# A change to a kernel

A Trainium2 kernel in raw Bass. Each change is traced through the code before it is run; then its result is given, and at the end why.

## The inputs

From the reference program:

~~~python
kernel_name = 'mk_xattn_ffn_d2_seqx_r8_9b0760'
~~~

The reference program's inputs, by name, type and shape:

~~~text
x: float32 [2, 512, 128]
ctx_1024: float32 [2, 77, 128]
L0_xattn_Wq: float32 [32, 128]
L0_xattn_bq: float32 [32]
L0_xattn_Wk: float32 [32, 128]
L0_xattn_bk: float32 [32]
L0_xattn_Wv: float32 [128, 128]
L0_xattn_bv: float32 [128]
L0_ffn_gate_w: float32 [8, 128]
L0_ffn_w1: float32 [8, 128, 128]
L0_ffn_b1: float32 [8, 128]
L0_ffn_w2: float32 [8, 128, 128]
L0_ffn_b2: float32 [8, 128]
L0_ffn_w3: float32 [8, 128, 128]
L0_ffn_b3: float32 [8, 128]
L0_ffn_sw1: float32 [128, 128]
L0_ffn_sb1: float32 [128]
L0_ffn_sw2: float32 [128, 128]
L0_ffn_sb2: float32 [128]
L0_ffn_sw3: float32 [128, 128]
L0_ffn_sb3: float32 [128]
L1_xattn_Wq: float32 [128, 128]
L1_xattn_bq: float32 [128]
L1_xattn_Wk: float32 [128, 128]
L1_xattn_bk: float32 [128]
L1_xattn_Wv: float32 [128, 128]
L1_xattn_bv: float32 [128]
L1_xattn_Wo: float32 [128, 128]
L1_xattn_bo: float32 [128]
L1_ffn_w_router: float32 [8, 128]
L1_ffn_w_gate: float32 [256, 128]
L1_ffn_w_down: float32 [8, 128, 256]
~~~

## The kernel

This version passes the check below. Parts that the changes do not touch are left out, as marked.

~~~python
from contextlib import ExitStack
import concourse.bass as bass
from concourse import mybir
F32 = mybir.dt.float32
BF16 = mybir.dt.bfloat16
U32 = mybir.dt.uint32
ALU = mybir.AluOpType
ACT = mybir.ActivationFunctionType
B, S, D = 2, 512, 128
KEYS = 77
P = 128
TILES = B * S // P
PER_BATCH = S // P
QK = 32
E = 8
INTER = 128
HIDDEN = 256
HEADS, HD = 16, 8
TOPK = 32
GROUPS = 4
HG = HEADS // GROUPS
GK = HG * KEYS
CAPACITY = float(-(-(B * S * 5) // (E * 4)))
EPS = 1e-5
TAKEN = -3.0e38
EARLY = [("ident", 128), ("ctxT", B * KEYS), ("wk0", QK), ("wq0", 2 * QK), ("wv0", D), ("bq0", 1), ("bk0", 1),
# ... lines 27 to 29 left out
NBIAS = 2 * E * INTER + 2 * INTER
# ... lines 31 to 38 left out
def build(nc, early_d, late_d, x_d, rows_d, w1_d, w3_d, w2_d, sw13_d, sw2_d, b2_d, wd_d, out_d):
    ctx = ExitStack()
    with ctx:
        def sb(name, shape, dt=F32):
            return ctx.enter_context(nc.sbuf_tensor(name, shape, dt))
        def psum(name, cols=512):
            return ctx.enter_context(nc.psum_tensor(name, [128, cols], F32))
# ... lines 46 to 58 left out
        w1 = sb("w1", [D, E * INTER])
        w3 = sb("w3", [D, E * INTER])
        w2 = sb("w2", [INTER, E * D])
        sw13 = sb("shared_w13", [D, 2 * INTER])
        sw2 = sb("shared_w2", [INTER, D])
# ... lines 64 to 68 left out
        bias3 = sb("bias3", [3, NBIAS], BF16)
        ones3 = sb("ones3", [3, P], BF16)
        eps_t = sb("eps_t", [128, 1])
        half_t = sb("half_t", [128, 1])
        k0 = sb("k0", [2 * QK, KEYS])
        v0 = sb("v0", [KEYS, B, D])
        qsel_bias = sb("qsel_bias", [2 * QK, TILES])
        k1 = sb("k1", [D, B, KEYS])
        kbd = sb("kbd", [D, B, HEADS, KEYS])
        v1 = sb("v1", [KEYS, B, HEADS, HD + 1])
# ... lines 79 to 84 left out
        xT = [sb(f"xT{k}", [D, P]) for k in range(4)]
        q0 = sb("q0", [2 * QK, P])
        th0 = sb("th0", [KEYS, P])
        sg0 = sb("sg0", [KEYS, P])
# ... lines 89 to 99 left out
        act0 = sb("act0", [P, E + 1, INTER])
        lin0 = sb("lin0", [P, E + 1, INTER])
        g0 = sb("g0", [P, E + 1, INTER])
        g0T = sb("g0T", [INTER, E + 1, P])
        qT1 = sb("qT1", [D, P])
        sw = [sb(f"scores{g}", [P, 2, GK]) for g in range(GROUPS)]
        top1 = sb("top1", [P, HEADS, 8])
        topr = sb("topr", [P, HEADS, 8])
# ... lines 108 to 110 left out
        pT = [sb(f"pT{n}", [KEYS, HG * P]) for n in range(2)]
# ... lines 112 to 134 left out
        R1 = psum("R1")
# ... lines 136 to 154 left out
        q0_mm, q0_act, z0_mm, tanh0, sigm0, o0_mm, x_attn0 = (
            sem(n) for n in ("q0_mm", "q0_act", "z0_mm", "tanh0", "sigm0", "o0_mm", "x_attn0"))
# ... lines 157 to 160 left out
        h1_mm, h3_mm, h1_act, h3_act, g0_lin, g0_set, g0T_mm, g0T_act = (
            sem(n) for n in ("h1_mm", "h3_mm", "h1_act", "h3_act", "g0_lin", "g0_set", "g0T_mm", "g0T_act"))
        y0_mm, x_moe0, x_bo = (sem(n) for n in ("y0_mm", "x_moe0", "x_bo"))
        q1_mm, q1_act, s1_mm, s1_act = (sem(n) for n in ("q1_mm", "q1_act", "s1_mm", "s1_act"))
        step, best_found = sem("step"), sem("best_found")
# ... lines 166 to 173 left out
        y1_mm, y1_act, y1_mul, y1_s4, y1_s2, y1_s1, xo_set = (
            sem(n) for n in ("y1_mm", "y1_act", "y1_mul", "y1_s4", "y1_s2", "y1_s1", "xo_set"))
        FIRST, LAST = 2, TILES - 3
        def real(t):
            return not isinstance(t, int) or 0 <= t < TILES
        def pass_when(eng, s, value):
            eng.wait_ge(s, value)
            if not isinstance(value, int):
# ... lines 182 to 191 left out
        def _(sp):
# ... lines 193 to 197 left out
            sp.dma_start(w3[:], w3_d).then_inc(w13_in, 16)
# ... lines 199 to 203 left out
            sp.dma_start(bias3[:], bias_dram).then_inc(bias_in, 16)
# ... lines 205 to 216 left out
        @block.tensor
        def _(pe):
            pe.wait_ge(early_in, 16)
            for b in range(B):
                cb = ctxT[:, b * KEYS:(b + 1) * KEYS]
                nc.tensor.matmul(R0[b * QK:(b + 1) * QK, 0:KEYS], e("wk0"), cb, start=True, stop=True)
                last = nc.tensor.matmul(R1[0:KEYS, b * D:(b + 1) * D], cb, e("wv0"), start=True, stop=True)
            last.then_inc(kv_mm, 1)
            def later_keys():
                pe.wait_ge(late_in, 16)
                nc.tensor.matmul(W[0][:, 0:B * KEYS], l("wk1"), ctxT, start=True, stop=True)
                for b in range(B):
                    last = nc.tensor.matmul(W[1][0:KEYS, b * D:(b + 1) * D], ctxT[:, b * KEYS:(b + 1) * KEYS],
                                            l("wv1"), start=True, stop=True)
                last.then_inc(kv_mm, 1)
            def turn_xn(k, t):
                pe.wait_ge(ln_done[k], t + 1)
                nc.tensor.transpose(xT_ps[k], xn[k][:], ident).then_inc(xT_mm[k], 1)
            def attn0_q(t):
                pe.wait_ge(xT_in[0], t + 1)
                nc.tensor.matmul(pA[0:2 * QK, 128:256], e("wq0"), xT[0][:], start=True, stop=True).then_inc(q0_mm, 1)
            def attn0_z(t):
                pe.wait_ge(q0_act, t + 1)
                if isinstance(t, int):
                    pe.wait_ge(kv_act, 2)
                nc.tensor.matmul(pA[0:KEYS, 256:384], k0[:], q0[:], start=True, stop=True).then_inc(z0_mm, 1)
            def attn0_o(t):
                if isinstance(t, int):
                    pe.wait_ge(kv_dve, 1)
                pe.wait_ge(sigm0, t + 1)
                nc.tensor.matmul(pA[:, 384:512], sg0[:], v0[:, t // PER_BATCH, :],
                                 start=True, stop=True).then_inc(o0_mm, 1)
            def route(k, t):
# ... lines 250 to 278 stand in the diff
                nc.tensor.matmul(R0[:, 0:256], xT[1][:], sw13[:], start=False, stop=True).then_inc(h1_mm, 1)
            def hidden(t):
                if not real(t + 3):
                    pe.wait_ge(y1_act, 2 * t)
                nc.tensor.matmul(R0[:, 256:512], xT[3][:], l("wg"), start=True, stop=True).then_inc(hid_mm, 1)
            def turn_c0(t):
                pe.wait_ge(c0_set, t + 1)
                nc.tensor.transpose(c0T_ps, c0[:], ident).then_inc(c0T_mm, 1)
            def turn_g(j, t):
                bank = (R1, R0, R1)[j]
                pe.wait_ge(g0_set, 3 * t + j + 1)
                if j == 0:
                    pe.wait_ge(h3_act, 3 * t + 2)
                elif j == 1:
                    pe.wait_ge(h3_act, 3 * t + 3)
                    pe.wait_ge(h1_act, 3 * t + 3)
                    if real(t - 3):
                        pe.wait_ge(hid_act, t - 2)
                else:
                    pe.wait_ge(g0T_act, 3 * t + 1)
                for n in range(4 if j < 2 else 1):
                    last = nc.tensor.transpose(bank[:, n * 128:(n + 1) * 128], g0[:, 4 * j + n, :], ident)
                last.then_inc(g0T_mm, 1)
            def turn_hidden(t):
# ... lines 303 to 305 left out
                for n in range(2):
                    last = nc.tensor.transpose(R1[:, 256 + n * 128:384 + n * 128], hid[:, n * 128:(n + 1) * 128],
                                               ident)
                last.then_inc(hidT_mm, 1)
            def moe0_out(t):
                if isinstance(t, int):
# ... lines 312 to 326 left out
            def moe1_out(n, t):
# ... lines 328 to 331 left out
                for k in range(2):
                    last = nc.tensor.matmul((R0, R1)[n][:], hidT[:, k, :], wd[:, k, n * 512:(n + 1) * 512],
                                            start=(k == 0), stop=(k == 1))
                last.then_inc(y1_mm, 1)
            def queries1(t):
                pe.wait_ge(xT_in[2], t + 1)
                nc.tensor.matmul(pB[:, 384:512], l("wq1"), xT[2][:], start=True, stop=True).then_inc(q1_mm, 1)
            def scores(g, t):
                bank = (R0, R1)[g % 2]
                if isinstance(t, int):
                    pe.wait_ge(kv_pool, 2)
                if g == 0:
                    pe.wait_ge(q1_act, t + 1)
                if g < 2:
                    if real(t - 3):
                        pe.wait_ge(y1_act, 2 * (t - 3) + g + 1)
                    pe.wait_ge(g0T_act, 3 * t + 3)
                else:
                    pe.wait_ge(s1_act, GROUPS * t + g - 1)
                nc.tensor.matmul(bank[:, 0:GK], qT1[:],
                                 kbd[:, t // PER_BATCH, g * HG:(g + 1) * HG, :].rearrange("p h k -> p (h k)"),
                                 start=True, stop=True).then_inc(s1_mm, 1)
            def turn_weights(g, t):
                n = GROUPS * t + g
                pe.wait_ge(weights_set, n + 1)
                if not (isinstance(t, int) and n < 2):
                    pe.wait_ge(pT_act, n - 1)
                for h in range(HG):
                    last = nc.tensor.transpose(W[g % 2][0:KEYS, h * P:(h + 1) * P], pw[:, h * KEYS:(h + 1) * KEYS],
                                               ident)
                last.then_inc(pT_mm, 1)
            def weigh_values(g, t):
                if isinstance(t, int):
# ... lines 365 to 368 left out
                for h in range(HG):
                    last = nc.tensor.matmul(pv_out[:, g * HG + h, :], pT[g % 2][:, h * P:(h + 1) * P],
                                            v1[:, t // PER_BATCH, g * HG + h, :], start=True, stop=True)
                last.then_inc(pv_mm, 1)
            def turn_cx(t):
                if not (isinstance(t, int) and t == 0):
                    pe.wait_ge(keep_set, t)
                pe.wait_ge(cx_set, t + 1)
                nc.tensor.transpose(pD[:, 0:128], cx[:].rearrange("p h d -> p (h d)"), ident).then_inc(cxT_mm, 1)
            def project1(t):
                pe.wait_ge(cxT_act, t + 1)
                nc.tensor.matmul(pD[:, 128:256], cxT[:], l("wo1"), start=True, stop=True).then_inc(o1_mm, 1)
            def body(i):
                a, b, c, d, m = i + 2, i + 1, i, i - 1, i - 2
                if isinstance(i, int) and i == -1:
                    later_keys()
# ... lines 385 to 395 stand in the diff
                    shared(b)
                if real(m):
# ... lines 398 to 435 stand in the diff
                    weigh_values(1, c)
# ... lines 437 to 455 stand in the diff
            iterations(pe, body)
        @block.vector
        def _(dve):
            nc.vector.memset(eps_t[:], EPS).then_inc(consts_set, 1)
            nc.vector.memset(half_t[:], -0.5).then_inc(consts_set, 1)
            nc.vector.memset(ones3[:], 1.0).then_inc(consts_set, 1)
            nc.vector.memset(c0[:, E:E + 1], 1.0).then_inc(consts_set, 1)
            nc.vector.memset(v1[:, :, :, HD:HD + 1], 1.0).then_inc(consts_set, 1)
            def values0():
                dve.wait_ge(kv_mm, 1)
                dve.wait_ge(rows_in, 16)
                nc.vector.tensor_tensor(v0[:], R1[0:KEYS, 0:B * D].rearrange("p (b d) -> p b d", b=B),
                                        bv0[0:KEYS].unsqueeze(1).to_broadcast([KEYS, B, D]),
                                        ALU.add).then_inc(kv_dve, 1)
# ... lines 470 to 478 left out
                                        ALU.subtract).then_inc(bias_split, 1)
                dve.wait_ge(bias_split, 4)
                nc.vector.tensor_copy(bias_hml[:, 2], bias_rest[:, 1]).then_inc(bias_split, 1)
            def values1():
                dve.wait_ge(kv_mm, 2)
                for b in range(B):
                    nc.vector.tensor_tensor(v1[:, b, :, 0:HD],
                                            W[1][0:KEYS, b * D:(b + 1) * D].rearrange("p (h d) -> p h d", h=HEADS),
                                            bv1[0:KEYS].rearrange("p (h d) -> p h d", h=HEADS),
                                            ALU.add).then_inc(kv_dve, 1)
            def stats(k, t):
                if k == 0:
                    if isinstance(t, int):
                        dve.wait_ge(x0_in if t == 0 else x_in, 16)
# ... lines 493 to 498 stand in the diff
                dve.wait_ge(ln_rstd[k], t + 1)
                nc.vector.tensor_scalar(xn[k][:], x[:, t, :], lnmv[k][:, 0:1], lnrs[k][:], ALU.subtract,
                                        ALU.mult).then_inc(ln_done[k], 1)
            def add_to_x(t, ready, product, done):
                dve.wait_ge(ready, t + 1)
                nc.vector.tensor_tensor(x[:, t, :], x[:, t, :], product, ALU.add).then_inc(done, 1)
# ... lines 505 to 510 stand in the diff
                                        ALU.subtract).then_inc(rt_log[k], 1)
# ... lines 512 to 627 stand in the diff
            act.wait_ge(kv_mm, 1)
            for b in range(B):
                part = slice(b * QK, (b + 1) * QK)
                nc.scalar.activation(k0[part], R0[part, 0:KEYS], ACT.Identity,
                                     bias=e("bk0")[part]).then_inc(kv_act, 1)
            nc.scalar.activation(qsel_bias[:], e("sel")[0:2 * QK], ACT.Identity,
                                 scale=e("bq0")[0:2 * QK]).then_inc(kv_act, 1)
            def keys1():
                act.wait_ge(kv_mm, 2)
                nc.scalar.activation(k1[:].rearrange("p b k -> p (b k)"), W[0][:, 0:B * KEYS], ACT.Identity,
                                     bias=l("bk1")).then_inc(kv_act, 1)
            def xT_copy(k, t):
                act.wait_ge(xT_mm[k], t + 1)
                nc.scalar.activation(xT[k][:], xT_ps[k], ACT.Identity).then_inc(xT_in[k], 1)
            def attn0_q(t):
                if isinstance(t, int):
                    act.wait_ge(kv_act, 3)
                pass_when(act, q0_mm, t + 1)
                nc.scalar.activation(q0[:], pA[0:2 * QK, 128:256], ACT.Identity, scale=e("sel")[0:2 * QK, t:t + 1]
                                     if isinstance(t, int) else e("sel")[0:2 * QK, bass.ds(t, 1)],
                                     bias=qsel_bias[:, t:t + 1] if isinstance(t, int) else qsel_bias[:, bass.ds(t, 1)]
                                     ).then_inc(q0_act, 1)
            def attn0_tanh(t):
                act.wait_ge(z0_mm, t + 1)
                nc.scalar.activation(th0[:], pA[0:KEYS, 256:384], ACT.Tanh, scale=0.5 * QK ** -0.5).then_inc(tanh0, 1)
            def route_exp(k, t):
                act.wait_ge(rt_log[k], t + 1)
                nc.scalar.activation(gexp[k][:], glog[k][:], ACT.Exp, accum_out=gsum[k][:]).then_inc(rt_exp[k], 1)
            def expert_act(j, t):
                act.wait_ge(h1_mm, 3 * t + j + 1)
                if j == 2 and real(t - 3):
                    act.wait_ge(hid_mm, t - 2)
# ... lines 660 to 671 stand in the diff
            def c0T_copy(t):
                act.wait_ge(c0T_mm, t + 1)
                nc.scalar.activation(c0T[:], c0T_ps, ACT.Identity).then_inc(c0T_act, 1)
            def gT_copy(j, t):
                act.wait_ge(g0T_mm, 3 * t + j + 1)
                if j == 2 and real(t - 3):
                    act.wait_ge(hidT_mm, t - 2)
                n = 4 if j < 2 else 1
                nc.scalar.activation(g0T[:, 4 * j:4 * j + n, :].rearrange("p e t -> p (e t)"),
                                     (R1, R0, R1)[j][:, 0:n * 128], ACT.Identity).then_inc(g0T_act, 1)
            def hidT_copy(t):
                act.wait_ge(hidT_mm, t + 1)
                nc.scalar.activation(hidT[:].rearrange("p k t -> p (k t)"), R1[:, 256:512],
                                     ACT.Identity).then_inc(hidT_act, 1)
            def y1_copy(n, t):
                act.wait_ge(y1_mm, 2 * t + n + 1)
                nc.scalar.activation(y1[:, n * 512:(n + 1) * 512], (R0, R1)[n][:], ACT.Identity).then_inc(y1_act, 1)
            def q1_copy(t):
                act.wait_ge(q1_mm, t + 1)
                nc.scalar.activation(qT1[:], pB[:, 384:512], ACT.Identity, bias=l("bq1")).then_inc(q1_act, 1)
            def scores_copy(g, t):
                act.wait_ge(s1_mm, GROUPS * t + g + 1)
                if not (isinstance(t, int) and t == 0):
                    act.wait_ge(exps, GROUPS * (t - 1) + g + 1)
                nc.scalar.activation(sw[g][:, 0, :], (R0, R1)[g % 2][:, 0:GK], ACT.Identity,
                                     scale=HD ** -0.5).then_inc(s1_act, 1)
            def weights_exp(g, t):
                act.wait_ge(less_max, GROUPS * t + g + 1)
                if not (isinstance(t, int) and t == 0 and g == 0):
                    act.wait_ge(weights_set, GROUPS * t + g)
                for h in range(HG):
                    cols = slice(h * KEYS, (h + 1) * KEYS)
                    last = nc.scalar.activation(ex[:, :, cols], sw[g][:, :, cols], ACT.Exp,
                                                bias=peak[:, g * HG + h:g * HG + h + 1])
                last.then_inc(exps, 1)
            def pT_copy(g, t):
                act.wait_ge(pT_mm, GROUPS * t + g + 1)
                nc.scalar.activation(pT[g % 2][:], W[g % 2][0:KEYS, :], ACT.Identity).then_inc(pT_act, 1)
            def cxT_copy(t):
                act.wait_ge(cxT_mm, t + 1)
                nc.scalar.activation(cxT[:], pD[:, 0:128], ACT.Identity).then_inc(cxT_act, 1)
            def body(i):
# ... lines 714 to 746 stand in the diff
                if real(d):
                    xT_copy(3, d)
                if real(c):
                    weights_exp(1, c)
                if real(a):
                    attn0_tanh(a)
                if real(m):
                    y1_copy(0, m)
                    y1_copy(1, m)
                if real(c):
                    pT_copy(1, c)
                if real(d):
                    route_exp(1, d)
# ... lines 760 to 779 stand in the diff
            def spread_keys():
                pool.wait_ge(kv_act, 4)
                for b in range(B):
                    nc.gpsimd.tensor_tensor(kbd[:, b], k1[:, b, :].unsqueeze(1).to_broadcast([D, HEADS, KEYS]),
                                            l("headmask").unsqueeze(2).to_broadcast([D, HEADS, KEYS]),
                                            ALU.mult).then_inc(kv_pool, 1)
            def rstd(k, t):
                pool.wait_ge(ln_mv[k], t + 1)
                nc.gpsimd.tensor_tensor(lnve[k][:], lnmv[k][:, 1:2], eps_t[:], ALU.add).then_inc(ln_ve[k], 1)
                pool.wait_ge(ln_ve[k], t + 1)
                nc.gpsimd.tensor_tensor(lnrs[k][:], lnve[k][:], half_t[:], ALU.pow).then_inc(ln_rstd[k], 1)
            def attn0_sigmoid(t):
                pass_when(pool, tanh0, t + 1)
                nc.gpsimd.tensor_scalar(sg0[:], th0[:], 0.5, 0.5, ALU.mult, ALU.add).then_inc(sigm0, 1)
            def route_mask(k, t):
                pass_when(pool, rt_idx[k], t + 1)
                nc.gpsimd.tensor_copy(gidf[k][:], gidx[k][:, 0:2]).then_inc(rt_idf[k], 1)
                pass_when(pool, rt_idf[k], t + 1)
                for n in range(2):
                    nc.gpsimd.tensor_scalar(gone[k][:, n], e("iota"), gidf[k][:, n:n + 1], None,
                                            ALU.is_equal).then_inc(rt_one[k], 1)
                pool.wait_ge(rt_one[k], 2 * t + 2)
                nc.gpsimd.tensor_tensor(gmask[k][:], gone[k][:, 0], gone[k][:, 1], ALU.add).then_inc(rt_mask[k], 1)
# ... lines 803 to 809 left out
            def gate_experts(j, t):
                pool.wait_ge(h1_act, 3 * t + j + 1)
                pool.wait_ge(h3_act, 3 * t + j + 1)
                if j == 2:
                    nc.gpsimd.tensor_tensor(g0[:, E], act0[:, E], lin0[:, E], ALU.mult).then_inc(g0_set, 1)
                    return
                part = slice(4 * j, 4 * j + 4)
                nc.gpsimd.tensor_tensor(lin0[:, part], lin0[:, part], act0[:, part], ALU.mult).then_inc(g0_lin, 1)
                pool.wait_ge(g0_lin, 2 * t + j + 1)
                nc.gpsimd.tensor_tensor(g0[:, part], lin0[:, part],
                                        c0[:, part].unsqueeze(2).to_broadcast([P, 4, INTER]),
                                        ALU.mult).then_inc(g0_set, 1)
            def add_bo(t):
                pass_when(pool, ln_done[2], t + 1)
                nc.gpsimd.tensor_tensor(x[:, t, :], x[:, t, :], bo, ALU.add).then_inc(x_bo, 1)
            def less_maximum(g, t):
                pass_when(pool, best_found, HEADS * t + HG * (g + 1))
                nc.gpsimd.tensor_scalar(peak[:, g * HG:(g + 1) * HG], top1[:, g * HG:(g + 1) * HG, 0], -1.0, None,
                                        ALU.mult).then_inc(less_max, 1)
            def keep_best(g, t):
                pool.wait_ge(exps, GROUPS * t + g + 1)
                nc.gpsimd.tensor_tensor(pw[:], ex[:, 0], ex[:, 1], ALU.subtract).then_inc(weights_set, 1)
            def count_kept(t):
                pool.wait_ge(cnt_mm, t + 1)
                nc.gpsimd.tensor_tensor(kept_before[:], kept_before[:], gmask[1][:], ALU.add).then_inc(kept_add, 1)
            def moe1_scale(t):
                pool.wait_ge(c1_set, t + 1)
                pool.wait_ge(y1_act, 2 * t + 2)
                nc.gpsimd.tensor_tensor(y1c[:].rearrange("p (e d) -> p e d", e=E), y1[:].rearrange("p (e d) -> p e d", e=E),
                                        c1[:].unsqueeze(2).to_broadcast([P, E, D]), ALU.mult).then_inc(y1_mul, 1)
            def moe1_add(t):
                pool.wait_ge(y1_mul, t + 1)
                nc.gpsimd.tensor_tensor(s4[:], y1c[:, 0:4 * D], y1c[:, 4 * D:], ALU.add).then_inc(y1_s4, 1)
                pool.wait_ge(y1_s4, t + 1)
                nc.gpsimd.tensor_tensor(s2[:], s4[:, 0:2 * D], s4[:, 2 * D:], ALU.add).then_inc(y1_s2, 1)
                pool.wait_ge(y1_s2, t + 1)
                nc.gpsimd.tensor_tensor(s1[:], s2[:, 0:D], s2[:, D:], ALU.add).then_inc(y1_s1, 1)
                pass_when(pool, y1_s1, t + 1)
                pass_when(pool, stored, 16 * (t + 1))
                nc.gpsimd.tensor_tensor(xo[:], s1[:], x[:, t, :], ALU.add).then_inc(xo_set, 1)
            nc.gpsimd.memset(kept_before[:], 0.0).then_inc(kept_add, 1)
            nc.gpsimd.memset(xo[:], 0.0).then_inc(stored, 16)
            def body(i):
                a, b, c, d, m = i + 2, i + 1, i, i - 1, i - 2
                if isinstance(i, int) and i == -2:
                    pool.wait_ge(consts_set, 5)
                if isinstance(i, int) and i == -1:
# ... lines 857 to 878 stand in the diff
                    less_maximum(1, c)
                    keep_best(1, c)
                if real(b):
# ... lines 882 to 903 stand in the diff
    import concourse.bacc as bacc
    from concourse.bass_utils import run_bass_kernel_spmd
    a = {k: np.asarray(v) for k, v in inputs.items()}
    f = np.float32
    def pad(v):
        v = v.reshape(-1, 1) if v.ndim == 1 else v
        return np.concatenate([v, np.zeros((128 - v.shape[0], v.shape[1]), f)]) if v.shape[0] < 128 else v
    batch_rows = np.repeat(np.eye(B, dtype=f), QK, axis=0)
    early = {
        "ident": np.eye(128, dtype=f),
        "ctxT": a["ctx_1024"].reshape(B * KEYS, D).T,
        "wk0": a["L0_xattn_Wk"].T,
        "wq0": np.concatenate([a["L0_xattn_Wq"].T] * 2, axis=1),
# ... lines 917 to 938 left out
    arrays = {
# ... lines 940 to 943 left out
        "w1": a["L0_ffn_w1"].transpose(1, 0, 2).reshape(D, E * INTER),
        "w3": a["L0_ffn_w3"].transpose(1, 0, 2).reshape(D, E * INTER),
        "w2": a["L0_ffn_w2"].transpose(1, 0, 2).reshape(INTER, E * D),
# ... lines 947 to 961 left out
~~~

## The check

Each version is built for the chip and then run in the instruction-level simulator with its race detector on. The run must end, and the outputs must be finite and agree with the reference within bounds. A version can fail by a data race, a semaphore race, a deadlock, NaN or inf, wrong values, a read of memory that it has not written, or a refusal by the build. The simulator fills memory that was never written with NaN and refuses most reads of bytes that still belong to an earlier tile.

## Change 1, to the kernel above

~~~diff
--- before.py
+++ after.py
@@ -250,29 +250,31 @@
                 pe.wait_ge(xT_in[k * 2 + 1], t + 1)
                 nc.tensor.matmul(logits[k], xT[k * 2 + 1][:], e("gate") if k == 0 else l("router"),
                                  start=True, stop=True).then_inc(rt_mm[k], 1)
-            def experts(j, t):
+            def experts_h1(j, t):
                 if isinstance(t, int):
                     pe.wait_ge(w13_in, 48)
                     pe.wait_ge(bias_in, 16)
                     pe.wait_ge(consts_set, 5)
-                cols = slice(j * 512, (j + 1) * 512)
                 if j == 1:
                     pe.wait_ge(h1_act, 3 * t + 1)
                 elif isinstance(t, int) and t == 0:
                     pe.wait_ge(kv_act, 2)
                 else:
                     pe.wait_ge(s1_act, GROUPS * t - 1)
+                cols = slice(j * 512, (j + 1) * 512)
                 nc.tensor.matmul(R0[:], ones3[:], bias3[:, cols], start=True, stop=False)
                 nc.tensor.matmul(R0[:], xT[1][:], w1[:, cols], start=False, stop=True).then_inc(h1_mm, 1)
+            def experts_h3(j, t):
                 if j == 1:
                     pe.wait_ge(h3_act, 3 * t + 1)
                 elif isinstance(t, int) and t == 0:
                     pe.wait_ge(kv_dve, 1)
                 else:
                     pe.wait_ge(s1_act, GROUPS * t)
-                nc.tensor.matmul(R1[:], ones3[:], bias3[:, E * INTER + j * 512:E * INTER + (j + 1) * 512],
-                                 start=True, stop=False)
-                nc.tensor.matmul(R1[:], xT[1][:], w3[:, cols], start=False, stop=True).then_inc(h3_mm, 1)
+                cols = slice(E * INTER + j * 512, E * INTER + (j + 1) * 512)
+                nc.tensor.matmul(R1[:], ones3[:], bias3[:, cols], start=True, stop=False)
+                nc.tensor.matmul(R1[:], xT[1][:], w3[:, j * 512:(j + 1) * 512],
+                                 start=False, stop=True).then_inc(h3_mm, 1)
             def shared(t):
                 pe.wait_ge(h1_act, 3 * t + 2)
                 nc.tensor.matmul(R0[:, 0:256], ones3[:], bias3[:, 2 * E * INTER:], start=True, stop=False)
@@ -385,11 +387,13 @@
                 if real(c):
                     scores(3, c)
                 if real(b):
-                    experts(0, b)
+                    experts_h1(0, b)
+                    experts_h3(0, b)
                 if real(d):
                     turn_weights(3, d)
                 if real(b):
-                    experts(1, b)
+                    experts_h1(1, b)
+                    experts_h3(1, b)
                 if real(d):
                     weigh_values(3, d)
                 if real(b):
@@ -398,38 +402,39 @@
                     hidden(m)
                 if real(b):
                     turn_c0(b)
+                    turn_g(0, b)
                 if real(d):
                     turn_cx(d)
                 if real(b):
-                    turn_g(0, b)
-                if real(d):
-                    project1(d)
-                if real(b):
                     turn_g(1, b)
-                    turn_g(2, b)
                 if real(m):
                     turn_hidden(m)
+                if real(b):
+                    turn_g(2, b)
+                if real(d):
+                    project1(d)
                 if real(c):
                     turn_weights(0, c)
                 if real(b):
                     moe0_out(b)
+                if real(a):
+                    turn_xn(0, a)
                 if real(c):
                     weigh_values(0, c)
-                if real(a):
-                    turn_xn(0, a)
-                    attn0_q(a)
-                if real(d):
-                    turn_xn(3, d)
                 if real(m):
                     moe1_out(0, m)
                 if real(a):
-                    attn0_z(a)
-                if real(d):
-                    route(1, d)
+                    attn0_q(a)
                 if real(m):
                     moe1_out(1, m)
+                if real(d):
+                    turn_xn(3, d)
+                if real(a):
+                    attn0_z(a)
                 if real(c):
                     turn_weights(1, c)
+                if real(d):
+                    route(1, d)
                 if real(a):
                     attn0_o(a)
                 if real(c):
@@ -437,19 +442,17 @@
                 if real(b):
                     turn_xn(2, b)
                     queries1(b)
+                    scores(0, b)
+                if real(a):
+                    turn_xn(1, a)
+                if real(b):
+                    scores(1, b)
+                if real(a):
+                    route(0, a)
                 if real(d):
                     counts(d)
-                if real(b):
-                    scores(0, b)
-                if real(a):
-                    turn_xn(1, a)
                 if real(c):
                     turn_weights(2, c)
-                if real(b):
-                    scores(1, b)
-                if real(a):
-                    route(0, a)
-                if real(c):
                     weigh_values(2, c)
                 if real(b):
                     scores(2, b)
@@ -493,6 +496,7 @@
                 else:
                     pass_when(dve, (x_attn0, x_moe0, x_attn1)[k - 1], t + 1)
                 nc.vector.bn_stats(lnst[k][:], x[:, t, :]).then_inc(ln_stats[k], 1)
+            def moments(k, t):
                 pass_when(dve, ln_stats[k], t + 1)
                 nc.vector.bn_aggr(lnmv[k][:], lnst[k][:]).then_inc(ln_mv[k], 1)
             def normalise(k, t):
@@ -505,6 +509,7 @@
             def route_best(k, t):
                 pass_when(dve, rt_mm[k], t + 1)
                 nc.vector.max(gmax[k][:], logits[k]).then_inc(rt_max[k], 1)
+            def route_index(k, t):
                 pass_when(dve, rt_max[k], t + 1)
                 nc.vector.max_index(gidx[k][:], gmax[k][:], logits[k]).then_inc(rt_idx[k], 1)
                 nc.vector.tensor_scalar(glog[k][:], logits[k], gmax[k][:, 0:1], None,
@@ -512,116 +517,170 @@
             def route_rec(k, t):
                 dve.wait_ge(rt_exp[k], t + 1)
                 nc.vector.reciprocal(grec[k][:], gsum[k][:]).then_inc(rt_rec[k], 1)
-            def find_best(pair, half, t):
+            def find_best(n32, t):
+                pair, r = n32 // 4, n32 % 4
                 g = pair // 2
-                if pair == 0 and half == 0:
+                if n32 == 0:
                     if not (isinstance(t, int) and t == 0):
                         pass_when(dve, best_found, HEADS * t)
                     dve.sem_clear(step)
-                if pair % 2 == 0 and half == 0:
+                if pair % 2 == 0 and r == 0:
                     pass_when(dve, s1_act, GROUPS * t + g + 1)
                 heads = (2 * pair, 2 * pair + 1)
-                for r in (0, 1) if half == 0 else (2, 3):
-                    n = (pair * 4 + r) * 4 - 2 * pair
-                    for j, h in enumerate(heads):
-                        cols = slice((h % HG) * KEYS, (h % HG + 1) * KEYS)
-                        if r > 0:
-                            dve.wait_ge(step, n + j - 1)
-                        nc.vector.max((topr if r else top1)[:, h, :], sw[g][:, 1 if r else 0, cols]).then_inc(step, 1)
-                    for j, h in enumerate(heads):
-                        cols = slice((h % HG) * KEYS, (h % HG + 1) * KEYS)
-                        dve.wait_ge(step, n + 1 + j)
-                        nc.vector.match_replace(sw[g][:, 1, cols], in_to_replace=(topr if r else top1)[:, h, :],
-                                                in_values=sw[g][:, 1 if r else 0, cols],
-                                                imm_value=TAKEN).then_inc(step if r < 3 else best_found, 1)
-            def context(t):
+                n = (pair * 4 + r) * 4 - 2 * pair
+                for j, h in enumerate(heads):
+                    cols = slice((h % HG) * KEYS, (h % HG + 1) * KEYS)
+                    if r > 0:
+                        dve.wait_ge(step, n + j - 1)
+                    nc.vector.max((topr if r else top1)[:, h, :], sw[g][:, 1 if r else 0, cols]).then_inc(step, 1)
+                for j, h in enumerate(heads):
+                    cols = slice((h % HG) * KEYS, (h % HG + 1) * KEYS)
+                    dve.wait_ge(step, n + 1 + j)
+                    nc.vector.match_replace(sw[g][:, 1, cols], in_to_replace=(topr if r else top1)[:, h, :],
+                                            in_values=sw[g][:, 1 if r else 0, cols],
+                                            imm_value=TAKEN).then_inc(step if r < 3 else best_found, 1)
+            def weight_sums(t):
                 dve.wait_ge(pv_mm, GROUPS * (t + 1))
                 nc.vector.reciprocal(rden[:], pv_out[:, :, HD]).then_inc(den_rec, 1)
+            def context(t):
                 dve.wait_ge(den_rec, t + 1)
                 nc.vector.tensor_tensor(cx[:], pv_out[:, :, 0:HD], rden[:].unsqueeze(2).to_broadcast([P, HEADS, HD]),
                                         ALU.mult).then_inc(cx_set, 1)
-            def combine1(t):
+            def keep_within(t):
                 dve.wait_ge(cnt_mm, t + 1)
                 nc.vector.scalar_tensor_tensor(keep[:], count_ps, CAPACITY, gmask[1][:], ALU.is_le,
                                                ALU.mult).then_inc(keep_set, 1)
+            def kept_gates(t):
                 dve.wait_ge(keep_set, t + 1)
                 nc.vector.scalar_tensor_tensor(tg[:], gexp[1][:], grec[1][:], keep[:], ALU.mult, ALU.mult,
                                                accum_out=tgs[:]).then_inc(tg_set, 1)
+            def kept_sum(t):
                 dve.wait_ge(tg_set, t + 1)
                 nc.vector.tensor_scalar(tge[:], tgs[:], 1e-6, None, ALU.add).then_inc(tge_set, 1)
+            def kept_rec(t):
                 dve.wait_ge(tge_set, t + 1)
                 nc.vector.reciprocal(tgr[:], tge[:]).then_inc(tgr_set, 1)
+            def combine1(t):
                 dve.wait_ge(tgr_set, t + 1)
                 nc.vector.tensor_scalar(c1[:], tg[:], tgr[:], None, ALU.mult).then_inc(c1_set, 1)
             def body(i):
                 a, b, c, d, m = i + 2, i + 1, i, i - 1, i - 2
                 if isinstance(i, int) and i == -2:
                     values0()
-                if isinstance(i, int) and i == -2:
                     split_bias()
                 if isinstance(i, int) and i == -1:
                     values1()
                 if real(c):
-                    find_best(0, 0, c)
+                    find_best(0, c)
+                if real(b):
+                    route_index(0, b)
+                if real(c):
+                    find_best(1, c)
+                    find_best(2, c)
+                    find_best(3, c)
                 if real(b):
                     route_rec(0, b)
                 if real(c):
-                    find_best(0, 1, c)
-                    find_best(1, 0, c)
-                    find_best(1, 1, c)
+                    find_best(4, c)
+                    find_best(5, c)
+                    find_best(6, c)
+                    find_best(7, c)
+                    find_best(8, c)
+                    find_best(9, c)
+                if real(d):
+                    weight_sums(d)
+                if real(c):
+                    find_best(10, c)
+                if real(a):
+                    stats(0, a)
                 if real(d):
                     context(d)
                 if real(c):
-                    find_best(2, 0, c)
-                if real(a):
-                    stats(0, a)
-                if real(c):
-                    find_best(2, 1, c)
+                    find_best(11, c)
+                if real(a):
+                    moments(0, a)
+                if real(c):
+                    find_best(12, c)
+                    find_best(13, c)
                 if real(d):
                     add_to_x(d, o1_mm, pD[:, 128:256], x_attn1)
+                if real(c):
+                    find_best(14, c)
+                if real(d):
                     stats(3, d)
                 if real(c):
-                    find_best(3, 0, c)
+                    find_best(15, c)
+                if real(d):
+                    moments(3, d)
+                if real(c):
+                    find_best(16, c)
                 if real(a):
                     normalise(0, a)
                 if real(c):
-                    find_best(3, 1, c)
+                    find_best(17, c)
+                    find_best(18, c)
                 if real(d):
                     normalise(3, d)
-                if real(c):
-                    find_best(4, 0, c)
                 if real(b):
                     add_to_x(b, y0_mm, pB[:, 128:256], x_moe0)
+                if real(c):
+                    find_best(19, c)
+                if real(b):
                     stats(2, b)
                 if real(c):
-                    find_best(4, 1, c)
+                    find_best(20, c)
+                if real(b):
+                    moments(2, b)
+                if real(c):
+                    find_best(21, c)
                 if real(d):
                     route_best(1, d)
                 if real(c):
-                    find_best(5, 0, c)
+                    find_best(22, c)
+                if real(d):
+                    route_index(1, d)
+                if real(c):
+                    find_best(23, c)
                 if real(b):
                     normalise(2, b)
+                if real(c):
+                    find_best(24, c)
                 if real(a):
                     add_to_x(a, o0_mm, pA[:, 384:512], x_attn0)
+                if real(d):
+                    route_rec(1, d)
+                if real(c):
+                    find_best(25, c)
+                if real(a):
                     stats(1, a)
                 if real(c):
-                    find_best(5, 1, c)
-                if real(d):
-                    route_rec(1, d)
-                if real(c):
-                    find_best(6, 0, c)
+                    find_best(26, c)
+                if real(a):
+                    moments(1, a)
+                if real(c):
+                    find_best(27, c)
+                if real(d):
+                    keep_within(d)
+                if real(c):
+                    find_best(28, c)
                 if real(a):
                     normalise(1, a)
-                if real(c):
-                    find_best(6, 1, c)
+                if real(d):
+                    kept_gates(d)
+                if real(c):
+                    find_best(29, c)
+                if real(d):
+                    kept_sum(d)
+                if real(c):
+                    find_best(30, c)
+                if real(d):
+                    kept_rec(d)
+                if real(c):
+                    find_best(31, c)
                 if real(d):
                     combine1(d)
-                if real(c):
-                    find_best(7, 0, c)
                 if real(a):
                     route_best(0, a)
-                if real(c):
-                    find_best(7, 1, c)
             iterations(dve, body)
         @block.scalar
         def _(act):
@@ -660,12 +719,13 @@
                 if j < 2:
                     nc.scalar.activation(act0[:, 4 * j:4 * j + 4, :].rearrange("p e i -> p (e i)"), R0[:],
                                          ACT.Silu).then_inc(h1_act, 1)
-                    act.wait_ge(h3_mm, 2 * t + j + 1)
-                    nc.scalar.activation(lin0[:, 4 * j:4 * j + 4, :].rearrange("p e i -> p (e i)"), R1[:],
-                                         ACT.Identity).then_inc(h3_act, 1)
                 else:
                     nc.scalar.activation(act0[:, E, :], R0[:, 0:INTER], ACT.Silu).then_inc(h1_act, 1)
                     nc.scalar.activation(lin0[:, E, :], R0[:, INTER:2 * INTER], ACT.Identity).then_inc(h3_act, 1)
+            def expert_lin(j, t):
+                act.wait_ge(h3_mm, 2 * t + j + 1)
+                nc.scalar.activation(lin0[:, 4 * j:4 * j + 4, :].rearrange("p e i -> p (e i)"), R1[:],
+                                     ACT.Identity).then_inc(h3_act, 1)
             def hidden_act(t):
                 act.wait_ge(hid_mm, t + 1)
                 nc.scalar.activation(hid[:], R0[:, 256:512], ACT.Silu).then_inc(hid_act, 1)
@@ -714,33 +774,38 @@
                 a, b, c, d, m = i + 2, i + 1, i, i - 1, i - 2
                 if isinstance(i, int) and i == -1:
                     keys1()
+                if real(b):
+                    route_exp(0, b)
                 if real(d):
                     weights_exp(3, d)
                 if real(c):
                     scores_copy(3, c)
                 if real(b):
                     expert_act(0, b)
+                    expert_lin(0, b)
                 if real(d):
                     pT_copy(3, d)
                 if real(b):
                     expert_act(1, b)
+                    expert_lin(1, b)
                     expert_act(2, b)
                 if real(m):
                     hidden_act(m)
                 if real(b):
                     c0T_copy(b)
+                if real(c):
+                    weights_exp(0, c)
                 if real(d):
                     cxT_copy(d)
-                if real(c):
-                    weights_exp(0, c)
                 if real(b):
                     gT_copy(0, b)
                     gT_copy(1, b)
-                    gT_copy(2, b)
+                if real(c):
+                    pT_copy(0, c)
                 if real(m):
                     hidT_copy(m)
-                if real(c):
-                    pT_copy(0, c)
+                if real(b):
+                    gT_copy(2, b)
                 if real(a):
                     xT_copy(0, a)
                     attn0_q(a)
@@ -760,20 +825,17 @@
                 if real(b):
                     xT_copy(2, b)
                     q1_copy(b)
+                    scores_copy(0, b)
+                if real(a):
+                    xT_copy(1, a)
                 if real(c):
                     weights_exp(2, c)
                 if real(b):
-                    scores_copy(0, b)
-                if real(a):
-                    xT_copy(1, a)
-                if real(b):
                     scores_copy(1, b)
                 if real(c):
                     pT_copy(2, c)
                 if real(b):
                     scores_copy(2, b)
-                if real(a):
-                    route_exp(0, a)
             iterations(act, body)
         @block.gpsimd
         def _(pool):
@@ -857,22 +919,21 @@
                     spread_keys()
                 if real(d):
                     less_maximum(3, d)
+                    keep_best(3, d)
                 if real(b):
                     route_mask(0, b)
-                if real(d):
-                    keep_best(3, d)
-                if real(b):
                     combine0(b)
                     gate_experts(0, b)
+                if real(c):
+                    less_maximum(0, c)
+                if real(b):
                     gate_experts(1, b)
                 if real(c):
-                    less_maximum(0, c)
+                    keep_best(0, c)
                 if real(b):
                     gate_experts(2, b)
                 if real(a):
                     rstd(0, a)
-                if real(c):
-                    keep_best(0, c)
                 if real(d):
                     rstd(3, d)
                 if real(c):
@@ -882,22 +943,22 @@
                     rstd(2, b)
                 if real(a):
                     attn0_sigmoid(a)
+                if real(d):
+                    route_mask(1, d)
                 if real(m):
                     moe1_scale(m)
-                if real(d):
-                    route_mask(1, d)
+                if real(b):
+                    add_bo(b)
                 if real(a):
                     rstd(1, a)
-                if real(b):
-                    add_bo(b)
                 if real(c):
                     less_maximum(2, c)
+                if real(d):
+                    count_kept(d)
+                if real(c):
+                    keep_best(2, c)
                 if real(m):
                     moe1_add(m)
-                if real(c):
-                    keep_best(2, c)
-                if real(d):
-                    count_kept(d)
             iterations(pool, body)
 def kernel(**inputs):
     import numpy as np
~~~

### Trace

1. The hunks in order.
 - PE: `experts` splits into `experts_h1` (R0, `h1_mm`) and `experts_h3` (R1, `h3_mm`).
 - PE body, first part: the two halves are called in sequence. `turn_g(0)` moves before `turn_cx`, and `turn_hidden` before `turn_g(2)` (both R1). `project1` moves later, and `turn_xn(0)`, `attn0_q`, `turn_xn(3)`, `attn0_z` and `route(1)` shift.
 - PE body, tail: now `scores(0,b)`, `turn_xn(1,a)`, `scores(1,b)`, `route(0,a)`, `counts(d)`, `turn_weights(2,c)`, `weigh_values(2,c)`, `scores(2,b)`.
 - DVE functions: `stats` loses `moments`; `route_best` loses `route_index`; `find_best` is numbered 0..31; `context` loses `weight_sums`; `combine1` splits into `keep_within`, `kept_gates`, `kept_sum`, `kept_rec`, `combine1`.
 - DVE body: these pieces are interleaved, and `route_index(0,b)` moves to the next iteration.
 - ACT: `expert_lin` splits off; `route_exp(0,b)` moves to the head of the next iteration; `weights_exp(0)`, `pT_copy(0)`, `gT_copy(2)`, `xT_copy(1)` and `weights_exp(2)` move.
 - Pool: `keep_best(3)`, `less_maximum(0)`, `keep_best(0)`, `route_mask(1)`, `add_bo`, `count_kept` and `moe1_add` move.

2. Expert split. The bias columns for w3 are `E * INTER + j * 512 ...`, and w3 itself is sliced `j * 512:(j + 1) * 512`, as before. Waits on `h1_act`, `h3_act`, `s1_act`, `kv_act` and `kv_dve` are kept per half. `start=True` opens and `start=False` continues in the same bank. On ACT, `expert_lin(0)` and `expert_lin(1)` directly follow their `expert_act`, which is the old order. Nothing changes here.

3. `find_best` numbering. n32 = 0..31 gives pair = n32 // 4 and r = n32 % 4, with the same `n` as before. For pair 0, r=0: n=0, and the replaces wait for 1 and 2. For r=1: n=4, so `max` waits for 3 and 4 and the replaces wait for 5 and 6. Pair 1, r=0 has n = 14: pair 0 contributed 4 maxes of 2 plus 3 replaces of 2, which is 14. The body calls all of 0 to 31 in order. `best_found` grows by 2 per pair, so group 0 is ready after n32 = 7, as `HEADS * t + HG * (g + 1)` expects.

4. `route_index(0,b)` in the next iteration. Tile 0's `route(0,0)` runs at i=-2 and `route_best(0,0)` ends DVE's i=-2. At i=-1, b=0 and `route_index(0,0)` waits for `rt_max` ≥ 1, which is met. It produces `rt_log`; ACT's `route_exp(0,0)` comes at i=-1 right after `keys1()`, and DVE's `route_rec` comes after it. Pool's `route_mask(0,b)` follows `keep_best(3,d)`, which needs `weights_exp(3,d)`, ACT's second call. ACT's first call needs only `route_index`, behind `find_best(0,c)`, whose `s1_act` came an iteration earlier. No cycle there.

5. R1 between `turn_hidden(m)` and `turn_g(2,b)`. Could `turn_g(2)` write R1[:,0:128] while `hidT_copy(m)` reads R1[:,256:512]? `turn_g(2)` has no `hidT_act` wait. On ACT, however, `pT_copy(0,c)` now stands before `hidT_copy(m)` and waits for `pT_mm` ≥ 4c+1. `turn_weights(0,c)` gives that, behind `turn_g(2,b)` on PE. The Trainium skill (TensorE page) has matmuls completing in program order and ScalarE's queue as strict FIFO, so the read comes after the write. With b and m real, c is real too, so `act.wait_ge(pT_mm, GROUPS * t + g + 1)` closes it.

6. R1 between `gT_copy(0,b)` and `turn_hidden(m)`. Formerly `turn_g(2)` with `pe.wait_ge(g0T_act, 3 * t + 1)` stood in front of `turn_hidden`. Now only `turn_g(1)` does, and its waits (`g0_set`, `h3_act`, `h1_act`, `hid_act`) do not cover `gT_copy(0)`. The waits inside `turn_hidden` are among the lines left out, so this stays open. It needs m real, so it starts no earlier than i=2.

7. The middle of the iteration. PE's `turn_cx(d)` needs `cx_set`. DVE's `context(d)` sits after `find_best(10,c)`, which needs `s1_act` only for group 1, so it is reachable. `project1(d)` sits after `turn_g(2,b)`, which needs `gate_experts(2,b)`, behind `keep_best(0,c)`, behind `weights_exp(0,c)`, behind `best_found` 16c+4 at n32 = 7. None of these needs `o1_mm`, so `add_to_x(d, o1_mm, ...)` after n32 = 13 can proceed.

8. `counts(d)` against `turn_xn(1,a)`. On PE the old order was `counts(d)`, `scores(0,b)`, `turn_xn(1,a)`; the new one has `turn_xn(1,a)` and `route(0,a)` before `counts(d)`. On DVE the old order was `normalise(1,a)`, then `combine1(d)`, whose first line waited for `cnt_mm`. The new order is `keep_within(d)`, `find_best(28,c)`, `normalise(1,a)`. Do both reversals together close a loop?

9. Run i=1: a=3, b=2, c=1, d=0, the first trip with d real.
 - DVE reaches `keep_within(0)`: `dve.wait_ge(cnt_mm, t + 1)` asks for `cnt_mm` ≥ 1.
 - `cnt_mm` is raised by PE's `counts(0)`. Its body is not printed, but the waits `cnt_mm, t + 1` in `keep_within` and `count_kept` both imply one increment per tile. No count has run at i ≤ 0, since d was not real.
 - PE must first pass `turn_xn(1,3)`: `pe.wait_ge(ln_done[k], t + 1)` asks for `ln_done[1]` ≥ 4.
 - `ln_done[1]` is raised only by `normalise(1,t)`, once per tile. By then it is 3, from tiles 0, 1 and 2 at i = -2, -1 and 0.
 - The fourth increment is `normalise(1,3)`, behind `keep_within(0)` on DVE's in-order queue.
 So DVE waits for PE's `counts(0)`, PE waits for DVE's `normalise(1,3)`, and neither can advance.

10. Could another engine free it? Pool's `rstd(1,3)` gives `ln_rstd[1]`, but `normalise` itself is a DVE instruction. ACT's `xT_copy(1,3)` only follows `turn_xn(1,3)`. The `if real(a)` and `if real(d)` blocks are separate, but at i=1 both are taken (TILES=8). Trips i=-2..0 skip `keep_within` and get through.

11. Remaining places. `gT_copy(2)` after `hidT_copy` means `hidT_act` no longer covers it. `moe0_out(b)`, earlier on PE than `moe1_out(1,m)`, needs all of g0T, but its waits are left out. The bank placement of `xT_ps`, `logits` and `count_ps` is not printed. The operands are the same as before, so no build rule comes into play.

12. Weighing. The cycle of step 9 is independent of timing and is met at i=1, before m is ever real, so ahead of the open question of step 6. The forecast is a deadlock between the tensor and vector queues on `cnt_mm` and `ln_done[1]`.

Verdict before the run: it deadlocks (chance of passing: 3 in 100).

### Result

The version deadlocked.

~~~text
DeadlockException: Deadlock detected!
simulate(): machine quiescent with 22 timeline(s) still parked — deadlock:
  core 0 I-1687: parked on SemWait { wait: SyncWait { sync_type: semaphore, id: 208, ant_name: Some("cnt_mm"), wait_mode: sem_ge_imm, wait_value: Some(1), wait_reg: None }, receive_overhead_ns: 7 }
  core 0 I-2880: parked on SemWait { wait: SyncWait { sync_type: semaphore, id: 139, ant_name: Some("xT_mm1"), wait_mode: sem_ge_imm, wait_value: Some(4), wait_reg: None }, receive_overhead_ns: 8 }
  core 0 I-3403: parked on SemWait { wait: SyncWait { sync_type: semaphore, id: 208, ant_name: Some("cnt_mm"), wait_mode: sem_ge_imm, wait_value: Some(1), wait_reg: None }, receive_overhead_ns: 35 }
[cut]
~~~

## Trying a fix

Step 9 found it: cnt_mm ≥ 1 is keep_within(0) on DVE and count_kept(0) on Pool; xT_mm1 ≥ 4 is ACT behind turn_xn(1,3). normalise(1,a) must precede keep_within(d). Two lost orders are mended too: step 6's gT_copy(0) read, and moe1_scale's reads before route_mask(1,d).

~~~diff
--- before.py
+++ after.py
@@ -409,4 +409,6 @@
                     turn_g(1, b)
                 if real(m):
+                    if real(b):
+                        pe.wait_ge(g0T_act, 3 * b + 1)
                     turn_hidden(m)
                 if real(b):
@@ -660,10 +662,10 @@
                 if real(c):
                     find_best(27, c)
+                if real(a):
+                    normalise(1, a)
                 if real(d):
                     keep_within(d)
                 if real(c):
                     find_best(28, c)
-                if real(a):
-                    normalise(1, a)
                 if real(d):
                     kept_gates(d)
@@ -944,8 +946,8 @@
                 if real(a):
                     attn0_sigmoid(a)
-                if real(d):
-                    route_mask(1, d)
                 if real(m):
                     moe1_scale(m)
+                if real(d):
+                    route_mask(1, d)
                 if real(b):
                     add_bo(b)
~~~

normalise(1,3) now needs only rstd(1,3), so turn_xn(1,3), route(0,3) and counts(0) follow and release keep_within(0). The added g0T_act wait is met by gT_copy(0,b), which needs only earlier PE work. With moe1_scale(m) ahead of route_mask(1,d), counts(d) again covers its reads of c1 and y1 in the last trips. The left-out waits and PSUM placements remain the main risk: a race that the deadlock hid. Chance of passing: 77 in 100.

The patched version passed the check.

The pass confirms that `normalise(1, a)` before `keep_within(d)` ends the deadlock; `counts(d)` before `turn_xn(1, a)` would be another place. The `g0T_act` wait guesses at left-out waits of `turn_hidden`. It and the Pool hunk, which takes back the move of `route_mask(1, d)` before `moe1_scale(m)`, are untested alone. That `counts(d)` covers the reads of `c1` and `y1` assumes that its body, which is left out, waits for `rt_mask[1]`. "needs only earlier PE work" is false: `gT_copy(0, b)` also stands behind `weights_exp(0, c)`, fed by Pool. The patched version was not run on a chip.

## Why change 1 failed

The deciding rule comes from the code: a wait holds everything behind it on its queue. Before the change the vector queue ran `normalise(1, a)` before its `cnt_mm` wait, and the tensor queue ran `counts(d)` before `turn_xn(1, a)`; either order alone avoids this cycle. The Trainium skill's PSUM page has VectorE strict FIFO and TensorE pulling only LDWEIGHTS ahead, so a chip would hang as well (not run).

The trace in hindsight. The forecast was right, and by the real cause. Step 9 decided it, after step 8 had noticed that both queues reversed their order; step 10 holds as well. Step 9 inferred one `cnt_mm` increment per tile without the body of `counts`, and the parked waits fit that. The failing run stopped before m is real, so it settles neither step 6 nor the `moe1_out` doubt of step 11. The patched version passed with a wait added for step 6, so it does not show whether the left-out lines already covered that read.

The trace lists the move of `route_mask(1)` in step 1 but does not weigh it. In the last trips, where a is no longer real, the printed lines show no other order between `moe1_scale(m)` reading `c1` and `combine1(d)` writing it. A `y1_mul` wait in `combine1` would supply that one, and one in `y1_copy` the matching order for `y1`. No run tested this alone.

To carry over. When work is reordered on two in-order queues that signal each other, list each pair of opposite cross-queue waits and check that the two signals are not both raised behind the waits: one signal queued behind the wait for the other is harmless alone, and the cycle needs this on both queues. With more queues, follow the waits and the queue orders round for a closed loop. Start with the first trip on which both blocks are active.
